# A change to a kernel

A Trainium2 kernel in raw Bass. Each change is traced through the code before it is run; then its result is given, and at the end why.

## The inputs

From the reference program:

~~~python
kernel_name = 'mk_vit_tower_d4_tok_img768_r4_236d19'
~~~

The reference program's inputs, by name, type and shape:

~~~text
x: float32 [16, 3, 96, 96]
L0_tok_W: float32 [768, 192]
L0_tok_b: float32 [192]
L0_attn_w_qkv: float32 [576, 192]
L0_attn_b_qkv: float32 [576]
L0_attn_w_proj: float32 [192, 192]
L0_attn_b_proj: float32 [192]
L0_ffn_w_gate: float32 [192, 16]
L0_ffn_expert_bias: float32 [16]
L0_ffn_wg: float32 [16, 192, 384]
L0_ffn_wu: float32 [16, 192, 384]
L0_ffn_wd: float32 [16, 384, 192]
L0_ffn_swg: float32 [192, 384]
L0_ffn_swu: float32 [192, 384]
L0_ffn_swd: float32 [384, 192]
L1_attn_Wq: float32 [192, 192]
L1_attn_bq: float32 [192]
L1_attn_Wk: float32 [192, 192]
L1_attn_bk: float32 [192]
L1_attn_Wv: float32 [192, 192]
L1_attn_bv: float32 [192]
L1_ffn_wq: float32 [192, 192]
L1_ffn_bq: float32 [192]
L1_ffn_wk: float32 [192, 192]
L1_ffn_bk: float32 [192]
L1_ffn_wv: float32 [192, 192]
L1_ffn_bv: float32 [192]
L1_ffn_wo: float32 [192, 192]
L1_ffn_bo: float32 [192]
L1_ffn_ln1_g: float32 [192]
L1_ffn_ln1_b: float32 [192]
L1_ffn_ln2_g: float32 [192]
L1_ffn_ln2_b: float32 [192]
L1_ffn_fc1_w: float32 [768, 192]
L1_ffn_fc1_b: float32 [768]
L1_ffn_fc2_w: float32 [192, 768]
L1_ffn_fc2_b: float32 [192]
L1_ffn_r_ln_g: float32 [192]
L1_ffn_r_ln_b: float32 [192]
L1_ffn_r_in_w: float32 [128, 192]
L1_ffn_r_in_b: float32 [128]
L1_ffn_r_o1_w: float32 [128, 256]
L1_ffn_r_o1_b: float32 [128]
L1_ffn_r_o2_w: float32 [64, 128]
L1_ffn_r_o2_b: float32 [64]
L1_ffn_r_o3_w: float32 [4, 64]
L1_ffn_r_o3_b: float32 [4]
L1_ffn_lra_down: float32 [3, 64, 192]
L1_ffn_lra_up: float32 [3, 192, 64]
L2_attn_A: float32 [192, 16]
L2_attn_W_delta: float32 [192, 192]
L2_attn_delta_bias: float32 [192]
L2_attn_W_B: float32 [3072, 192]
L2_attn_W_C: float32 [3072, 192]
L2_ffn_Wg: float32 [128, 192]
L2_ffn_e_bias: float32 [128]
L2_ffn_W_gate_up: float32 [128, 192, 928]
L2_ffn_W_down: float32 [128, 464, 192]
L2_ffn_Wsg: float32 [192, 928]
L2_ffn_Wsu: float32 [192, 928]
L2_ffn_Wsd: float32 [928, 192]
L3_attn_W_qkv: float32 [192, 576]
L3_attn_b_qkv: float32 [576]
L3_attn_W_proj: float32 [192, 192]
L3_attn_b_proj: float32 [192]
L3_ffn_gate_w: float32 [192, 16]
L3_ffn_gate_b: float32 [16]
L3_ffn_fc1_w: float32 [16, 192, 384]
L3_ffn_fc1_b: float32 [16, 384]
L3_ffn_ln_w: float32 [16, 384]
L3_ffn_ln_b: float32 [16, 384]
L3_ffn_fc2_w: float32 [16, 384, 192]
L3_ffn_fc2_b: float32 [16, 192]
~~~

## The kernel

This version passes the check below. Parts that the changes do not touch are left out, as marked.

~~~python
from contextlib import ExitStack
import numpy as np
import concourse.bass as bass
from concourse import mybir
F32 = mybir.dt.float32
F32R = mybir.dt.float32r
U32 = mybir.dt.uint32
BF16 = mybir.dt.bfloat16
ALU = mybir.AluOpType
ACT = mybir.ActivationFunctionType
AX = mybir.AxisListType
IMAGES, SEQ, DIM = 16, 36, 192
TOKENS = IMAGES * SEQ
Q = 96
HALF = TOKENS // 2
PATCH_K = 6
PAIR = 2 * SEQ
PAIRS = TOKENS // PAIR
TILE = 96
TILES = TOKENS // TILE
HEADS, HEAD_DIM = 12, 16
# ... lines 22 to 28 left out
ZEROS = 6
SETS = 2
EPS = 1e-5
R = 128
MOE = {
    "L0": dict(experts=16, top=2, pairs=2, cap=TOKENS, width=384, chunks=3, group=3, between=(2, 1, 1, 1, 0)),
    "L2": dict(experts=128, top=6, pairs=6, cap=192, width=464, chunks=4, group=4, between=(5, 1, 1, 2, 1)),
    "L3": dict(experts=16, top=3, pairs=4, cap=TOKENS, width=384, chunks=3, group=5),
}
for _m in MOE.values():
    _steps = -(-((TOKENS * _m["pairs"] + _m["experts"] * (R - 1)) // R) // STEP)
# ... lines 40 to 46 stand in the diff
              ("levels", 128, 5), ("levels_cap", 128, 5), ("vtok", TILE, TILES * 8), ("apart", PAIR, PAIR),
              ("same", PAIR, PAIR), ("headmask", 128, 3)],
    "tok": [("tokW", 128, PATCH_K * DIM), ("tokb", Q, 2)],
    "L0a": [("l0qkv", Q, 6 * DIM), ("l0qkvb", Q, 6), ("l0proj", Q, 2 * DIM), ("l0projb", Q, 2),
            ("L0gate", Q, 32), ("L0gateb", TILE, 16)],
# ... lines 52 to 65 left out
class Tower:
    def __init__(self, nc, ctx, dram):
# ... lines 68 to 74 left out
        self.zero = ctx.enter_context(nc.sbuf_tensor("zero", [128, ZEROS * DIM], F32))
        self.unread = ctx.enter_context(nc.sbuf_tensor("unread", [128, 64], F32))
        self.table_loads = 0
        self.zeroed = ctx.enter_context(nc.semaphore("rows_zeroed"))
        self.p, self.full, self.packed = {}, {}, {}
        for g, items in GROUPS.items():
            t = self.packed[g] = ctx.enter_context(nc.sbuf_tensor(f"par_{g}", [128, WIDTHS[g]], F32))
            at = 0
            for name, parts, n in items:
                self.p[name] = t[0:parts, at:at + n]
                self.full[name] = t[:, at:at + n]
# ... lines 86 to 92 stand in the diff
        self.shared_in = {k: ctx.enter_context(nc.semaphore(f"shared_in_{k}")) for k in ("L0", "L2")}
        spent = self.packed["L1f"]
        n1, n2 = dram["L2s1"].shape[1], dram["L2s2"].shape[1]
        self.shared_L2 = spent[:, 0:n1], spent[:, n1:n1 + n2]
    def pair(self, i):
# ... lines 98 to 112 left out
def spread(ap, axis, n):
    a = ap.unsqueeze(axis)
    shape = list(a.shape)
    shape[axis] = n
    return a.broadcast_to(shape)
def chained(eng, sem):
    count = [0]
    def link(ins):
        count[0] += 1
        ins.then_inc(sem, 1)
        eng.wait_ge(sem, count[0])
    return link
def load_all(T):
    nc = T.nc
    with ExitStack() as ctx:
# ... lines 128 to 130 left out
        products = T.sem("tok_products")
# ... lines 132 to 134 left out
        def _(sp):
            sp.dma_start(T.packed["tok"][:, :], T.dram["tok"]).then_inc(T.loaded["tok"], 16)
            sp.dma_start(wtok[:, 0:3, :], T.dram["patches"][:, 0:3, :]).then_inc(patches_in, 16)
            sp.dma_start(wtok[:, 3:6, :], T.dram["patches"][:, 3:6, :]).then_inc(patches_in, 16)
            for g in GROUPS:
                if g != "tok":
                    sp.dma_start(T.packed[g][:, :], T.dram[g]).then_inc(T.loaded[g], 16)
# ... lines 142 to 148 stand in the diff
        @block.vector
        def _(dve):
            dve.memset(T.zero[:, :], 0.0).then_inc(zero_ready, 1)
            dve.memset(T.x_full[Q:128, :, :], 0.0)
# ... lines 153 to 158 stand in the diff
            pe.wait_ge(patches_in, 32)
            for u in range(4):
                m, s = u // 2, HALF * (u % 2)
                for k in range(PATCH_K):
                    mm = pe.matmul(T.bank[u][0:Q, 0:HALF], W[:, k, Q * m:Q * m + Q], wtok[:, k, s:s + HALF],
                                   start=(k == 0), stop=(k == PATCH_K - 1))
                mm.then_inc(products, 1)
        @block.scalar
        def _(act):
            for u in range(4):
                m, s = u // 2, HALF * (u % 2)
                act.wait_ge(products, u + 1)
# ... lines 171 to 175 left out
def layer_norm(T, name, x, out, meanwhile=None, on_pool=None, affine=(), func=None):
    nc = T.nc
    HT = TILES // 2
# ... lines 179 to 263 left out
def linear(T, name, outs, terms, lhsT, rhs, by_act=None, by_dve=None, size=Q, after=None, on_pool=None):
# ... lines 265 to 268 left out
    with ExitStack() as ctx:
        products = T.sem(f"{name}_products")
# ... lines 271 to 274 left out
        def _(pe):
            for u, (m, at) in enumerate(units):
# ... lines 277 to 284 left out
                mm.then_inc(products, 1)
        @block.scalar
        def _(act):
            for u, (m, at) in enumerate(units):
                if on_act[u]:
                    act.wait_ge(products, u + 1)
                    by_act(m, at, T.bank[u % 8][0:sizes[m], 0:HALF]).then_inc(act_took, 1)
        @block.vector
        def _(dve):
            for u, (m, at) in enumerate(units):
                if not on_act[u]:
                    dve.wait_ge(products, u + 1)
# ... lines 297 to 306 left out
def values_by_token(T, name, x, w, v, group, bias=None, clear=None):
    nc = T.nc
    units = TOKENS // group // 2
    with ExitStack() as ctx:
        products = T.sem(f"{name}_products")
# ... lines 312 to 319 left out
        def _(pe):
            for u in range(units):
# ... lines 322 to 328 left out
                mm.then_inc(products, 1)
        @block.vector
        def _(dve):
            if clear is not None:
                dve.wait_ge(cleared, 1)
            for u in range(units):
                dve.wait_ge(products, u + 1)
                got = cols(T.bank[u % 8][0:group, 0:2 * DIM], 2)
                if bias is None:
                    dve.tensor_copy(v[:, 2 * u:2 * u + 2, :], got).then_inc(taken, 1)
                else:
                    dve.tensor_tensor(v[:, 2 * u:2 * u + 2, :], got, spread(bias, 1, 2), ALU.add).then_inc(taken, 1)
def wide_attention(T, name, qk, v, softmax_scale, linear_scale, take):
    nc = T.nc
    per = PAIRS // 2
    with ExitStack() as ctx:
# ... lines 345 to 351 left out
        step = sem("dve_step")
# ... lines 353 to 379 left out
        def _(dve):
            link = chained(dve, step)
            for g in range(2):
                dve.wait_ge(scored, g + 1)
                got = cols(T.bank[g][0:PAIR, 0:PAIR * per], per)
                part = sm[:, per * g:per * g + per, :]
                top = mx[:, per * g:per * g + per]
                if softmax_scale:
                    link(dve.tensor_tensor(part, got, spread(T.p["apart"], 1, per), ALU.add))
                    link(dve.tensor_reduce(top, part, AX.X, ALU.max))
                    dve.tensor_tensor(part, part, spread(top, 2, PAIR), ALU.subtract).then_inc(lowered, 1)
                else:
                    dve.scalar_tensor_tensor(probs_t[:, per * g:per * g + per, :], got, linear_scale,
                                             spread(T.p["same"], 1, per), ALU.mult, ALU.mult).then_inc(turned_in, 1)
            if softmax_scale:
                for g in range(2):
# ... lines 396 to 400 left out
                    dve.tensor_tensor(part, part, spread(tot, 2, PAIR), ALU.mult).then_inc(probs, 1)
# ... lines 402 to 416 left out
def head_attention(T, name, qk, v, vb, att, sparse):
# ... lines 418 to 423 left out
    with ExitStack() as ctx:
        def sb(what, shape, dt=F32):
            return ctx.enter_context(nc.sbuf_tensor(f"{name}_{what}", shape, dt))
# ... lines 427 to 447 left out
        def _(pe):
            pe.wait_ge(spread_q, 2 * H3)
            for g in range(BATCHES):
                for i in range(PER):
                    b = PER * g + i
                    for c in range(2):
                        for half in range(2):
                            rows = slice(TALL * half, TALL * half + 3 * HEAD_DIM)
# ... lines 456 to 498 left out
        def _(act):
# ... lines 500 to 515 left out
            def take_turned(g):
                for i in range(0, PER, 2):
                    act.wait_ge(turned, 2 * g + i // 2 + 1)
                    got = T.bank[2 * (g % 2) + i // 2][:, 0:4 * ROWS].rearrange("p (b c h q) -> p b c h q", b=2, c=2, h=H3)
                    act.copy(pt[:, PER * g + i:PER * g + i + 2, :, :, :], got).then_inc(pt_in, 1)
# ... lines 521 to 543 left out
        def _(dve):
# ... lines 545 to 548 left out
            def lower(g):
# ... lines 550 to 553 left out
                if sparse:
                    for i in n:
                        ins = dve.max(top8[:, i, :], sc[:, i, :])
                    link(ins)
                    for i in n:
                        ins = dve.match_replace(kept[:, i, :], top8[:, i, :], sc[:, i, :], -3.0e38)
                    link(ins)
                    for i in n:
                        ins = dve.max(next8[:, i, :], kept[:, i, :])
# ... lines 563 to 569 left out
                dve.tensor_tensor(part, part, spread(top, 2, SEQ), ALU.subtract).then_inc(lowered, 1)
            def normalize(g):
# ... lines 572 to 578 left out
                dve.tensor_tensor(part, part, spread(tot, 2, SEQ), ALU.mult).then_inc(probs, 1)
# ... lines 580 to 587 left out
def values_by_head(T, name, x, w, v):
    nc = T.nc
    units = IMAGES // 2
    with ExitStack() as ctx:
        products = T.sem(f"{name}_products")
# ... lines 593 to 605 left out
        def _(dve):
            for u in range(units):
                dve.wait_ge(products, u + 1)
                got = cols(T.bank[u][0:SEQ, 0:2 * DIM], 2).rearrange("p b (i a d) -> p b i a d", i=6, a=2)
                to = v[0:SEQ, 2 * u:2 * u + 2, :].rearrange("p b (i a d) -> p b i a d", i=6, a=2)
                dve.tensor_copy(to[:, :, :, 0, :], got[:, :, :, 0, :]).then_inc(dve_took, 1)
        @block.scalar
        def _(act):
            for u in range(units):
                act.wait_ge(dve_took, u + 1)
                got = cols(T.bank[u][0:SEQ, 0:2 * DIM], 2).rearrange("p b (i a d) -> p b i a d", i=6, a=2)
                to = v[64:64 + SEQ, 2 * u:2 * u + 2, :].rearrange("p b (i a d) -> p b i a d", i=6, a=2)
                act.copy(to[:, :, :, 1, :], got[:, :, :, 1, :]).then_inc(act_took, 1)
# ... lines 619 to 622 left out
def biased(T, out, bias, func=ACT.Identity):
# ... lines 624 to 653 left out
def layer1_block(T):
    nc, p = T.nc, T.p
    with ExitStack() as outer:
# ... lines 657 to 659 left out
        bits = outer.enter_context(nc.sbuf_tensor("b1_bits", [128, 2, TOKENS], F32))
# ... lines 661 to 663 left out
        with ExitStack() as ctx:
            def sb(what, shape):
                return ctx.enter_context(nc.sbuf_tensor(f"b1_{what}", shape, F32))
# ... lines 667 to 679 left out
            with nc.Block() as block:
                @block.vector
                def _(dve):
                    ev = e[:, 0, :].rearrange("p (b t) -> p b t", b=IMAGES)
                    dve.tensor_reduce(g[:, :], ev[:, :, 1:SEQ], AX.X, ALU.add).then_inc(summed, 1)
# ... lines 685 to 704 left out
        with ExitStack() as ctx:
            def sb(what, shape):
                return ctx.enter_context(nc.sbuf_tensor(f"b1_{what}", shape, F32))
# ... lines 708 to 721 left out
        with ExitStack() as ctx:
            def sb(what, shape):
                return ctx.enter_context(nc.sbuf_tensor(f"b1_{what}", shape, F32))
# ... lines 725 to 744 left out
        with ExitStack() as ctx:
            def sb(what, shape):
                return ctx.enter_context(nc.sbuf_tensor(f"b1_{what}", shape, F32))
# ... lines 748 to 759 left out
def add_unit(T, out, x):
    def add(m, at):
        return T.nc.gpsimd.tensor_tensor(out[:, m, at], out[:, m, at], x[:, m, at], ALU.add)
    return add
def selective_scan(T):
# ... lines 765 to 767 left out
    with ExitStack() as ctx:
        def sb(what, shape, dt=F32):
            return ctx.enter_context(nc.sbuf_tensor(f"ssm_{what}", shape, dt))
# ... lines 771 to 855 left out
        def _(act):
# ... lines 857 to 886 left out
            act.copy(cols(y_rest[:, :], 2), T.pair(REST_AT)[0:64, :, 0:HALF]).then_inc(y_out, 1)
        @block.gpsimd
        def _(pool):
# ... lines 890 to 897 left out
            for t in range(n_tiles):
# ... lines 899 to 903 left out
                pool.tensor_tensor(bx[t % NB][:, :], bsel[t % NB][:, :], xs[:, of(t), :], ALU.mult).then_inc(bx_made, 1)
# ... lines 905 to 907 left out
        def _(dve):
            dve.tensor_copy(x_top[64:128, :], T.zero[64:128, 0:TOKENS]).then_inc(x_split, 1)
            dve.reciprocal(inv_a[:, :], p["sA"])
            for j in range(2):
                dve.wait_ge(laid, j + 1)
                dve.tensor_copy(cols(xs[:, j, :], 2), T.pair(j)[:, :, 0:HALF]).then_inc(xs_in, 1)
# ... lines 914 to 926 left out
            dve.tensor_tensor(delta[:, :, :], relu[:, :, :], mag[:, :, :], ALU.add).then_inc(delta_made, 1)
            for t in range(n_tiles):
# ... lines 929 to 938 left out
                dve.tensor_tensor_scan(st[:, :], d[:, :], drive[t % NB][:, :], 0.0, ALU.mult, ALU.add).then_inc(scanned, 1)
# ... lines 940 to 946 left out
            dve.tensor_copy(cols(y_wide[:, :], 2), T.pair(WIDE_AT)[:, :, 0:HALF]).then_inc(y_out, 1)
# ... lines 948 to 952 left out
class Experts:
    def __init__(self, T, key, ctx):
        nc, m = T.nc, MOE[key]
        self.T, self.key, self.ctx = T, key, ctx
        self.E, self.K, self.B, self.C = m["experts"], m["pairs"], m["blocks"], m["chunks"]
# ... lines 958 to 961 left out
        self.x_rows, self.y_rows = T.x_rows[key], T.y_rows[key]
        self.plan = self.sb("plan", [1, self.B + 2], U32)
        self.idx = self.sb("idx", [R, self.B, 2], U32)
# ... lines 965 to 972 left out
    def sb(self, what, shape, dt=F32):
        return self.ctx.enter_context(self.T.nc.sbuf_tensor(f"{self.key}_{what}", shape, dt))
# ... lines 975 to 982 left out
class Shared:
    HID, RING = 6, 4
    def __init__(self, T, key, ctx):
        nc, m = T.nc, MOE[key]
        sb = lambda what, shape: ctx.enter_context(nc.sbuf_tensor(f"{key}_{what}", shape, F32))
        self.T, self.C = T, m["chunks"] * (2 if key == "L2" else 1)
# ... lines 989 to 998 left out
    def first(self, pe, s, bank, start, end):
        for u in range(start, end):
            f, part = u // 2, u % 2
            if u >= self.RING:
                pe.wait_ge(self.out, 2 * self.C * s + u - self.RING + 1)
# ... lines 1004 to 1008 left out
    def second(self, pe, s, bank):
        pe.wait_ge(self.hidden, self.C * (s + 1))
# ... lines 1011 to 1015 left out
    def take(self, act, s, bank):
        if s:
            act.wait_ge(self.down, 2)
        for u in range(2 * self.C):
            v = self.C * s + u // 2
            act.wait_ge(self.made, 2 * self.C * s + u + 1)
            got = self.T.bank[bank + u % self.RING][0:self.N, 0:HALF]
            if u % 2 == 0:
                if v >= self.HID:
                    act.wait_ge(self.hidden, v - self.HID + 1)
                act.activation(self.hid[:, v % self.HID, :], got, ACT.Silu).then_inc(self.out, 1)
            else:
                act.copy(self.up[:, u // 2, :], got).then_inc(self.out, 1)
    def products(self, eng, s, start, end):
        for f in range(start, end):
            v = self.C * s + f
            eng.wait_ge(self.out, 2 * v + 2)
            eng.tensor_tensor(self.up[:, f, :], self.hid[:, v % self.HID, :], self.up[:, f, :], ALU.mult).then_inc(self.hidden, 1)
    def add(self, dve, s, bank):
        for mo in range(2):
            at = slice(HALF * s, HALF * s + HALF)
            dve.wait_ge(self.down, 2 * s + mo + 1)
            dve.tensor_tensor(self.T.h[:, mo, at], self.T.h[:, mo, at], self.T.bank[bank + mo][0:Q, 0:HALF], ALU.add)\
                .then_inc(self.in_h, 1)
class Tail:
    def __init__(self, X, ctx, space):
        T, key = X.T, X.key
        self.X, self.T, self.K = X, T, X.K
        sb = lambda what, shape: ctx.enter_context(T.nc.sbuf_tensor(f"{key}_{what}", shape, F32))
        self.got = space[0:TILE, 0:TILES * X.K * DIM].rearrange("p (i k d) -> p i k d", i=TILES, k=X.K)
        self.acc = sb("acc", [TILE, TILES, DIM])
        self.summed_y = sb("sum_y", [TILE, TILES, DIM])
        self.all_stored = T.sem(f"{key}_all_stored")
# ... lines 1049 to 1055 stand in the diff
            sp.dma_start(self.got[:, at, :, :], rows[:, at, 0:self.K, :]).then_inc(self.fetched[half], 16)
    def dve(self, dve):
        T, K, got, acc, HT = self.T, self.K, self.got, self.acc, TILES // 2
        link = chained(dve, self.step)
        if self.X.shared:
            self.X.shared.products(dve, 1, 0, self.X.shared.C)
        for half in range(2):
            at = slice(HT * half, HT * half + HT)
            dve.wait_ge(self.fetched[half], 16)
            if K > 2:
                n = K // 2
                link(dve.tensor_tensor(got[:, at, 0:n, :], got[:, at, 0:n, :], got[:, at, n:K, :], ALU.add))
            ins = dve.tensor_tensor(acc[:, at, :], got[:, at, 0, :], got[:, at, 1, :], ALU.add)
            if K == 6:
                link(ins)
                ins = dve.tensor_tensor(acc[:, at, :], acc[:, at, :], got[:, at, 2, :], ALU.add)
            ins.then_inc(self.added, 1)
        if self.X.shared:
            self.X.shared.add(dve, 1, 4)
            dve.wait_ge(self.X.shared.in_h, 4)
# ... lines 1076 to 1086 left out
    def pe(self, pe):
        T, HT = self.T, TILES // 2
# ... lines 1089 to 1100 left out
def experts(T, key):
    with ExitStack() as ctx:
        X = Experts(T, key, ctx)
        X.shared = shared = None if key == "L3" else Shared(T, key, ctx)
        def meanwhile(sp):
            if key == "L0":
                sp.dma_start(shared.s1, T.dram["L0s1"]).then_inc(T.shared_in[key], 16)
                sp.dma_start(shared.s2, T.dram["L0s2"]).then_inc(T.shared_in[key], 16)
            sp.wait_ge(T.loaded[f"{key}a"], 16)
        layer_norm(T, f"{key}f_ln", T.h, T.xn, meanwhile, func=ACT.Sigmoid if key == "L2" else ACT.Exp)
        route(X)
        (run_normed_blocks if key == "L3" else run_blocks)(X)
def route(X):
    T, key = X.T, X.key
    nc, p = T.nc, T.p
    E, K, B, CAP = X.E, X.K, X.B, MOE[key]["cap"]
    HT, shared = TILES // 2, X.shared
    with ExitStack() as ctx:
        def sb(what, shape, dt=F32):
            return ctx.enter_context(nc.sbuf_tensor(f"{key}_{what}", shape, dt))
        sem = lambda what: T.sem(f"{key}_{what}")
        xrow = sb("xrow", [TILE, TILES, 256 + E])
        value = xrow[:, :, 256:256 + E]
        choice, marked = sb("choice", [TILE, TILES, E]), sb("marked", [TILE, TILES, E])
        best = sb("best", [TILE, TILES, 8])
        mask = sb("mask", [TILE, TILES, E], BF16)
        keep = sb("keep", [TILE, TILES, E]) if CAP < TOKENS else mask
        slot, slot8 = sb("slot", [TILE, TILES, E]), sb("slot8", [TILE, TILES, 8])
        slot_u, pos_u = sb("slot_u", [TILE, TILES, 8], U32), sb("pos_u", [TILE, TILES, 8], U32)
# ... lines 1130 to 1148 stand in the diff
        def _(sp):
# ... lines 1150 to 1156 stand in the diff
        @block.tensor
        def _(pe):
            for g in range(2):
                for j in range(HT):
                    i = HT * g + j
# ... lines 1162 to 1171 left out
            done = [0]
            def shared_units(n):
                end = min(done[0] + n, 2 * shared.C)
                for u in range(done[0], end):
                    if u == 0:
                        pe.wait_ge(shared.weights_in, 32)
                    if 1 <= u < shared.RING:
                        pe.wait_ge(xt_in, u)
                    shared.first(pe, 0, 4, u, u + 1)
# ... lines 1181 to 1189 left out
            for g in range(2):
                at = T.bank[g][0:TILE, 0:HT * E]
                pe.matmul(at, T.before_bf[0:TILE, 0:TILE], mask[:, HT * g:HT * g + HT, :], start=True, stop=False)
                for i in range(HT * g + HT - 1):
                    first = max(i + 1, HT * g) - HT * g
                    last = i == HT * g + HT - 2
                    mm = pe.matmul(at[:, E * first:HT * E], T.ones_bf[0:TILE, 0:TILE], spread(mask[:, i, :], 1, HT - first),
                                   start=False, stop=last and not one_group)
                mm.then_inc(located, 1)
            if shared:
# ... lines 1200 to 1203 left out
            for g in range(2):
                if not one_group:
                    pe.wait_ge(kept, g + 1)
                pe.matmul(T.bank[g][0:TILE, 0:HT * E], nblk[:, 0:1].broadcast_to([E, TILE]),
                          spread(p["before_r"][0:E, 0:E], 1, HT), start=False, stop=True, skip_group_check=not one_group)\
                    .then_inc(started, 1)
            if shared:
                shared_units(between[2])
            pe.wait_ge(compared, 1)
            pe.matmul(T.bank[2][0:1, 8:8 + B], p["ones"][0:E, 0:1], past[:, :], start=True, stop=True).then_inc(planned, 1)
            if shared:
# ... lines 1215 to 1220 stand in the diff
                mm.then_inc(pairs_used, 1)
                if shared:
                    shared_units(between[4])
            if shared:
                shared_units(2 * shared.C)
                shared.second(pe, 0, 4)
            else:
                pe.wait_ge(picks, 1)
# ... lines 1229 to 1232 left out
                mm.then_inc(picks_turned, 1)
                pe.wait_ge(picks_in, 2)
                for u in range(4):
                    mo, s = u // 2, u % 2
                    pe.matmul(T.bank[4 + u][0:Q, 0:HALF], p["L3b2"][:, Q * mo:Q * mo + Q], b2_of[:, HALF * s:HALF * s + HALF],
                              start=True, stop=True).then_inc(b2_made, 1)
        @block.scalar
        def _(act):
            if key == "L2":
# ... lines 1242 to 1245 left out
            for u in range(TILES // 2):
                act.wait_ge(x_turned, u + 1)
                act.copy(xrow[:, 2 * u:2 * u + 2, 0:DIM], cols(T.bank[5 + u][0:TILE, 0:2 * DIM], 2)).then_inc(xt_in, 1)
            if key != "L2":
# ... lines 1250 to 1252 left out
            if shared:
                shared.take(act, 0, 4)
            else:
                act.wait_ge(picks_turned, 1)
                for s in range(2):
                    act.copy(b2_of[:, HALF * s:HALF * s + HALF], T.bank[4 + s][0:E, 0:HALF]).then_inc(picks_in, 1)
                T.load_table(ACT.Gelu)
        @block.gpsimd
# ... lines 1261 to 1268 stand in the diff
            pool.wait_ge(x_stored, 16)
            pool.wait_ge(T.zeroed, 16 * (len(MOE) + TILES))
            for j in range(STEP):
                X.gather(pool, j)
        @block.vector
        def _(dve):
            link = chained(dve, step)
            gate_bias = p[f"{key}gateb"]
            for g in range(2):
                at = slice(HT * g, HT * g + HT)
                if key == "L2":
                    dve.wait_ge(valued, g + 1)
                    ins = dve.tensor_tensor(choice[:, at, :], value[:, at, :], spread(gate_bias, 1, HT), ALU.add)
                else:
                    dve.wait_ge(logits_made, g + 1)
                    ins = dve.tensor_tensor(choice[:, at, :], cols(T.bank[g][0:TILE, 0:HT * E], HT), spread(gate_bias, 1, HT), ALU.add)
                link(ins)
            if key == "L3":
                link(dve.memset(choice[:, :, 0:1], -1.0e9))
            for i in range(TILES):
                ins = dve.max(best[:, i, :], choice[:, i, :])
            link(ins)
            if key != "L2":
# ... lines 1292 to 1301 left out
            for i in range(TILES):
                ins = dve.match_replace(marked[:, i, :], best[:, i, :], choice[:, i, :], -3.0e38)
            link(ins)
            ins = dve.tensor_tensor(mask[:, :, :], marked[:, :, :], choice[:, :, :], ALU.not_equal)
            if key == "L3":
                link(ins)
                ins = dve.memset(mask[:, :, 0:1], 1.0)
            ins.then_inc(masked, 1)
# ... lines 1310 to 1313 left out
            dve.tensor_reduce(nblk[:, :], over[:, :], AX.X, ALU.add).then_inc(blocks_known, 1)
            if CAP < TOKENS:
                for g in range(2):
                    at = slice(HT * g, HT * g + HT)
                    dve.wait_ge(located, g + 1)
                    dve.scalar_tensor_tensor(keep[:, at, :], cols(T.bank[g][0:TILE, 0:HT * E], HT), float(CAP), mask[:, at, :],
                                             ALU.is_lt, ALU.mult).then_inc(kept, 1)
                dve.wait_ge(kept, 2)
            dve.wait_ge(ends_made, 1)
            dve.tensor_copy(X.plan[0:1, B:B + 1], T.bank[2][0:1, 2:3]).then_inc(plan_known, 1)
            link(dve.tensor_copy(ends[:, :], T.bank[2][0:E, 1:2]))
            dve.tensor_scalar(past[:, :], p["iota"][0:E, 0:B], ends[:, 0:1], None, ALU.is_ge).then_inc(compared, 1)
            for g in range(2):
                at = slice(HT * g, HT * g + HT)
                dve.wait_ge(started, g + 1)
                ins = dve.scalar_tensor_tensor(slot[:, at, :], cols(T.bank[g][0:TILE, 0:HT * E], HT), float(R), keep[:, at, :],
                                               ALU.add, ALU.mult)
                link(ins)
            for i in range(TILES):
                ins = dve.max(slot8[:, i, :], slot[:, i, :])
            link(ins)
            dve.wait_ge(planned, 1)
# ... lines 1336 to 1359 stand in the diff
                if key == "L2":
                    link(dve.tensor_scalar(stat[:, :], stat[:, :], 1e-20, 0.4, ALU.add, ALU.mult))
                dve.reciprocal(X.norm[:, :], stat[:, :])
            else:
                link(dve.reciprocal(X.norm[:, :], stat[:, :]))
                link(dve.tensor_tensor(picked[:, :, :], value[:, :, :], mask[:, :, :], ALU.mult))
                dve.tensor_tensor(picked[:, :, :], picked[:, :, :], spread(X.norm[:, :], 2, E), ALU.mult).then_inc(picks, 1)
            if shared:
                shared.add(dve, 0, 4)
            else:
                for u in range(4):
                    mo, s = u // 2, u % 2
                    at = slice(HALF * s, HALF * s + HALF)
                    dve.wait_ge(b2_made, u + 1)
                    dve.tensor_tensor(T.h[:, mo, at], T.h[:, mo, at], T.bank[4 + u][0:Q, 0:HALF], ALU.add)
def run_blocks(X):
    T, key = X.T, X.key
    nc, p = T.nc, T.p
    B, I, C, N, E, group = X.B, X.I, X.C, X.N, X.E, X.group
# ... lines 1379 to 1381 left out
    with ExitStack() as ctx:
        def sb(what, shape, n=STEP):
            return [ctx.enter_context(nc.sbuf_tensor(f"{key}_{what}{j}", shape, F32)) for j in range(n)]
# ... lines 1385 to 1388 left out
        X.w1, X.w2 = w1, w2
# ... lines 1390 to 1423 left out
        def _(pool):
            for h in range(SETS):
                pool.dma_start(first[0:1, h:h + 1], T.dram["const"][0:1, 0:1]).then_inc(stored[h], 16)
            def step(r, q, s):
# ... lines 1428 to 1437 left out
                pool.tensor_copy(X.rows_in[1 - h][:, :], X.idx[:, bass.ds((q + 1) * STEP, STEP), 0]).then_inc(X.idx_in, 1)
# ... lines 1439 to 1442 left out
                pool.tensor_copy(rows_out[h][:, :], X.idx[:, bass.ds(q * STEP, STEP), 1]).then_inc(out_known, 1)
# ... lines 1444 to 1501 left out
        def _(act):
            def step(r, q, s):
                def silu(j):
                    act.wait_ge(gate, q * STEP + j + 1)
                    act.activation(hid[j][:, :, :], cols(gate_bank[j % 2][0:N, 0:C * R], C), ACT.Silu).then_inc(acted, 1)
# ... lines 1507 to 1538 left out
def run_normed_blocks(X):
    T, key = X.T, X.key
    nc, p = T.nc, T.p
    B, I, C, N, E, group = X.B, X.I, X.C, X.N, X.E, X.group
# ... lines 1543 to 1545 left out
    with ExitStack() as ctx:
        def sb(what, shape, n=STEP):
            return [ctx.enter_context(nc.sbuf_tensor(f"{key}_{what}{j}", shape, F32)) for j in range(n)]
# ... lines 1549 to 1552 left out
        X.w1, X.w2 = w1, w2
# ... lines 1554 to 1595 left out
        def _(pool):
# ... lines 1597 to 1600 left out
            def step(r, q, s):
                h = s // STEP
                pool.wait_ge(y_in, q * STEP + STEP)
                pool.tensor_copy(X.rows_in[1 - h][:, :], X.idx[:, bass.ds((q + 1) * STEP, STEP), 0]).then_inc(X.idx_in, 1)
# ... lines 1605 to 1609 left out
                pool.tensor_copy(rows_out[h][:, :], X.idx[:, bass.ds(q * STEP, STEP), 1]).then_inc(out_known, 1)
                pool.wait_ge(out_known, q + 1)
                for j in range(STEP):
                    pool.wait_ge(squared, q * STEP + j + 1)
                    pool.sem_inc(noted, 1)
                    pool.tensor_scalar(inv[j][:, :], squares[j][:, :], 1.0 / I, EPS, ALU.mult, ALU.add).then_inc(pool_seen, 1)
# ... lines 1616 to 1690 left out
        def _(dve):
# ... lines 1692 to 1694 left out
            def step(r, q, s):
                def low(j):
                    dve.wait_ge(acted, q * STEP + j + 1)
                    dve.tensor_scalar(low_mean[j][:, :], total[j][:, :], -1.0 / I, None, ALU.mult).then_inc(lowered, 1)
# ... lines 1699 to 1702 left out
                def affine(j):
                    dve.wait_ge(turned_back, q * STEP + j + 1)
                    for f in range(C):
                        gain = C * DIM + f
                        ins = dve.tensor_scalar(act_out[j][:, f, :], other[j][:, R * f:R * f + R], w2[s + j][:, gain:gain + 1],
                                                w2[s + j][:, gain + C:gain + C + 1], ALU.mult, ALU.add)
                    ins.then_inc(hidden, 1)
# ... lines 1710 to 1721 left out
def layer3_attention(T):
    nc, p = T.nc, T.p
    with ExitStack() as ctx:
        def sb(what, shape):
            return ctx.enter_context(nc.sbuf_tensor(f"a3_{what}", shape, F32))
# ... lines 1727 to 1763 left out
def build(nc, dram, stages=STAGES):
    with ExitStack() as ctx:
        T = Tower(nc, ctx, dram)
# ... lines 1767 to 1770 left out
        for s in stages:
            if s in plain:
                def meanwhile(sp):
                    sp.wait_ge(T.loaded[s], 16)
                    if s == "L2a":
                        for to, name in zip(T.shared_L2, ("L2s1", "L2s2")):
                            sp.dma_start(to, T.dram[name]).then_inc(T.shared_in["L2"], 16)
# ... lines 1778 to 1781 left out
            elif s.endswith("f"):
                experts(T, s[:2])
# ... lines 1784 to 1787 left out
def vec(*bs):
    return np.concatenate([b.reshape(-1, Q).T for b in bs], axis=1)
def chunks(w, n):
    return w.reshape(-1, n, w.shape[1]).transpose(1, 0, 2).reshape(n, -1)
def constants():
    i = np.arange(128)
    pair = np.arange(PAIR) // SEQ
    same = (pair[:, None] == pair[None, :])
    q, t, k = np.meshgrid(np.arange(TILE), np.arange(TILES), np.arange(8), indexing="ij")
    b = np.arange(MAX_BLOCKS)
    return {
        "ident": np.eye(128), "ones": np.ones((128, 128)), "mean192": np.full((Q, Q), 1 / DIM),
        "before": i[:, None] < i[None, :], "upto": i[:, None] <= i[None, :], "before_r": R * (i[:, None] < i[None, :]),
        "iota": np.broadcast_to(b, (128, MAX_BLOCKS)), "iota_r": np.broadcast_to(R * (b + 1), (128, MAX_BLOCKS)),
# ... lines 1802 to 1808 stand in the diff
def scan_channels():
    d, n = np.zeros((SCAN_TILES, 128), int), np.zeros((SCAN_TILES, 128), int)
    lane = np.arange(128)
    for t in range(SCAN_TILES):
        pair, r = t // 3, t % 3
        d[t] = lane if r < 2 else 128 + lane % 64
        n[t] = 2 * pair + (r if r < 2 else lane // 64)
    return d, n
def by_threes(w):
    w = w.reshape(w.shape[0], 4, 3 * HEAD_DIM)
    return np.concatenate([w, np.zeros((w.shape[0], 4, 16), w.dtype)], axis=2).reshape(w.shape[0], -1)
def layout(x):
    in_pairs = np.arange(DIM).reshape(2, 2, 3, HEAD_DIM).transpose(0, 2, 1, 3).reshape(-1)
    def rows(b, n):
        return np.broadcast_to(b.reshape(1, -1), (n, b.size))
    f = constants()
    f.update(tokW=chunks(x["L0_tok_W"], 128), tokb=vec(x["L0_tok_b"]),
             l0qkv=fm(x["L0_attn_w_qkv"].T), l0qkvb=vec(x["L0_attn_b_qkv"]), l0proj=fm(x["L0_attn_w_proj"].T),
             l0projb=vec(x["L0_attn_b_proj"]), L0gate=fm(x["L0_ffn_w_gate"]), L0gateb=rows(x["L0_ffn_expert_bias"], TILE),
             l1q=fm(x["L1_attn_Wq"].T), l1k=fm(x["L1_attn_Wk"].T), l1v=fm(x["L1_attn_Wv"].T),
             l1qkb=vec(x["L1_attn_bq"], x["L1_attn_bk"]), l1vb=rows(x["L1_attn_bv"], PAIR))
# ... lines 1830 to 1897 left out
~~~

## The check

Each version is built for the chip and then run in the instruction-level simulator with its race detector on. The run must end, and the outputs must be finite and agree with the reference within bounds. A version can fail by a data race, a semaphore race, a deadlock, NaN or inf, wrong values, a read of memory that it has not written, or a refusal by the build. The simulator fills memory that was never written with NaN and refuses most reads of bytes that still belong to an earlier tile. The race detector takes semaphore waits and drains, with what follows from them, as order. Queue order serves between TensorE's matmuls and transposes, except in the row-tile case below; on another engine it does not order a compute instruction's write after an earlier compute instruction's read, whatever the distance. It also counts as data races, when nothing orders them, two engines on one PSUM bank and 32-partition quadrant, reads included; two matmuls from different row tiles of one tiling mode into one bank and quadrant; and two Pool instructions in which different Q7 cores both read or both write the same 16 partitions, the cores being counted from each operand's start partition. A wait on an engine's compute instruction covers its earlier compute instructions. Most reads of SBUF or PSUM bytes last written under another tensor's name are refused, padding included.

## Change 1, to the kernel above

~~~diff
--- before.py
+++ after.py
@@ -40,7 +40,7 @@
     _m["groups"] = -(-_steps // (SETS * _m["group"]))
     _m["blocks"] = STEP * (SETS * _m["group"] * _m["groups"] + 1)
 MAX_BLOCKS = max(_m["blocks"] for _m in MOE.values())
-SPARE = 8 * (TOKENS + 1)
+SPARE = 8 * R * (TILES + 1)
 GROUPS = {
     "const": [("ident", 128, 128), ("ones", 128, 128), ("mean192", Q, Q), ("before", 128, 128), ("upto", 128, 128),
               ("before_r", 128, 128), ("iota", 128, MAX_BLOCKS), ("iota_r", 128, MAX_BLOCKS), ("trash", 128, MAX_BLOCKS),
@@ -86,7 +86,8 @@
                 at += n
         self.ones_bf = ctx.enter_context(nc.sbuf_tensor("ones_bf", [128, 128], BF16))
         self.before_bf = ctx.enter_context(nc.sbuf_tensor("before_bf", [128, 128], BF16))
-        self.x_rows = {k: nc.dram_tensor(f"x_rows_{k}", [1 + TOKENS, 256 + m["experts"]], F32, kind="Internal").ap()
+        self.iota_bf = ctx.enter_context(nc.sbuf_tensor("iota_bf", [128, MAX_BLOCKS], BF16))
+        self.x_rows = {k: nc.dram_tensor(f"x_rows_{k}", [R * (TILES + 1), 256 + m["experts"]], F32, kind="Internal").ap()
                        for k, m in MOE.items()}
         self.y_rows = {k: nc.dram_tensor(f"y_rows_{k}", [SPARE + R * m["blocks"], DIM], F32, kind="Internal").ap()
                        for k, m in MOE.items()}
@@ -142,7 +143,7 @@
             sp.wait_ge(zero_ready, 1)
             for k, m in MOE.items():
                 sp.dma_start(T.x_rows[k][0:1, :], T.zero[0:1, 0:256 + m["experts"]]).then_inc(T.zeroed, 16)
-            rows = T.y_rows["L2"][8:8 + 8 * TOKENS, :].rearrange("(i p k) d -> p i k d", p=TILE, k=8)
+            rows = T.y_rows["L2"][8 * R:SPARE, :].rearrange("(i p k) d -> p i k d", p=R, k=8)[0:TILE]
             for i in range(TILES):
                 sp.dma_start(rows[:, i, 0:6, :], cols(T.zero[0:TILE, 0:6 * DIM], 6)).then_inc(T.zeroed, 16)
             sp.wait_ge(T.loaded["const"], 16)
@@ -153,6 +154,7 @@
             dve.wait_ge(T.loaded["const"], 16)
             dve.tensor_copy(T.ones_bf[:, :], T.p["ones"])
             dve.tensor_copy(T.before_bf[:, :], T.p["before"])
+            dve.tensor_copy(T.iota_bf[:, :], T.p["iota_r"])
         @block.tensor
         def _(pe):
             pe.wait_ge(T.loaded["tok"], 16)
@@ -1049,7 +1051,7 @@
         self.fetched = [T.sem(f"{key}_fetched{i}") for i in range(2)]
         self.added, self.scaled, self.turned, self.step = (T.sem(f"{key}_{x}") for x in ("added", "y_scaled", "y_turned", "sum_step"))
     def sp(self, sp):
-        rows = self.X.y_rows[8:8 + 8 * TOKENS, :].rearrange("(i p k) d -> p i k d", p=TILE, k=8)
+        rows = self.X.y_rows[8 * R:SPARE, :].rearrange("(i p k) d -> p i k d", p=R, k=8)[0:TILE]
         sp.wait_ge(self.all_stored, 1)
         for half in range(2):
             at = slice(TILES // 2 * half, TILES // 2 * half + TILES // 2)
@@ -1130,19 +1132,20 @@
         pos, base = sb("pos", [TILE, TILES, 8]), sb("base", [TILE, TILES, 8])
         over, nblk, ends = sb("over", [E, 5]), sb("nblk", [E, 1]), sb("ends", [E, 1])
         past = sb("past", [E, B])
-        at_row = [sb(f"at_row{i}", [TILE, K, R]) for i in range(2)]
-        at_block = [sb(f"at_block{i}", [TILE, K, B]) for i in range(2)]
-        spare, where_u = sb("spare", [R, B]), sb("where_u", [R, B], U32)
+        at_row = [sb(f"at_row{i}", [TILE, K, R], BF16) for i in range(2)]
+        at_block = [sb(f"at_block{i}", [TILE, K, B], BF16) for i in range(2)]
+        code, spare, y_row = sb("code", [R, B]), sb("spare", [R, B]), sb("y_row", [R, B])
+        lane, tile, pair = (sb(x, [R, B], U32) for x in ("lane", "tile", "pair"))
         picked = sb("picked", [TILE, TILES, E])
         stat = sb("stat", [TILE, TILES])
         if not shared:
             b2_of = sb("b2_of", [E, TOKENS])
         (logits_made, x_turned, xt_in, valued, chosen, lowered, masked, counted, located, kept, blocks_known, ends_made,
          started, compared, planned, plan_known, paired, pairs_used, indexed, table_known, x_doubled, x_stored, step,
-         b2_made, picks, picks_turned, picks_in) = map(
+         b2_made, picks, picks_turned, picks_in, positions, rows_marked) = map(
             sem, ("logits_made", "x_turned", "xt_in", "valued", "chosen", "lowered", "masked", "counted", "located", "kept",
                   "blocks_known", "ends_made", "started", "compared", "planned", "plan_known", "paired", "pairs_used",
-                  "indexed", "table_known", "x_doubled", "x_stored", "dve_step", "b2_made", "picks", "picks_turned", "picks_in"))
+                  "indexed", "table_known", "x_doubled", "x_stored", "dve_step", "b2_made", "picks", "picks_turned", "picks_in", "positions", "rows_marked"))
         block = ctx.enter_context(nc.Block())
         w = cols(p[f"{key}gate"], 2)
         @block.sync
@@ -1150,7 +1153,7 @@
             sp.wait_ge(xt_in, TILES // 2)
             sp.wait_ge(x_doubled, 1)
             sp.wait_ge(valued, 2)
-            sp.dma_start(X.x_rows[1:1 + TOKENS, :].rearrange("(i p) d -> p i d", p=TILE), xrow[:, :, :]).then_inc(x_stored, 16)
+            sp.dma_start(X.x_rows[R:, :].rearrange("(i p) d -> p i d", p=R)[0:TILE], xrow[:, :, :]).then_inc(x_stored, 16)
             sp.wait_ge(plan_known, 2)
             for j in range(STEP):
                 X.load(sp, j, j)
@@ -1215,6 +1218,7 @@
                 shared_units(between[3])
             for i in range(TILES):
                 pe.wait_ge(paired, i + 1)
+                pe.wait_ge(rows_marked, i + 1)
                 for k in range(K):
                     mm = pe.matmul(T.bank[3][0:R, 0:B], at_row[i % 2][:, k, :], at_block[i % 2][:, k, :],
                                    start=(i == 0 and k == 0), stop=(i == TILES - 1 and k == K - 1))
@@ -1261,8 +1265,20 @@
         def _(pool):
             pool.wait_ge(xt_in, TILES // 2)
             pool.tensor_copy(xrow[:, :, DIM:256], xrow[:, :, 128:DIM]).then_inc(x_doubled, 1)
+            early = shared.C // 2 if shared else 0
             if shared:
-                shared.products(pool, 0, 0, shared.C)
+                shared.products(pool, 0, 0, early)
+            pool.wait_ge(positions, 1)
+            for i in range(TILES):
+                if i >= 2:
+                    pool.wait_ge(pairs_used, i - 1)
+                pool.tensor_tensor(at_row[i % 2][:, :, :], spread(p["iota"][0:TILE, 0:R], 1, K),
+                                   pos[:, i, 0:K].unsqueeze(2).broadcast_to([TILE, K, R]), ALU.is_equal).then_inc(rows_marked, 1)
+                if shared and i % 2:
+                    done = early + i // 2
+                    shared.products(pool, 0, done, min(done + 1, shared.C))
+            if shared:
+                shared.products(pool, 0, min(early + TILES // 2, shared.C), shared.C)
             pool.wait_ge(table_known, 1)
             pool.tensor_copy(X.rows_in[0][:, :], X.idx[:, 0:STEP, 0]).then_inc(X.idx_in, 1)
             pool.wait_ge(X.idx_in, 1)
@@ -1336,24 +1352,28 @@
             dve.tensor_scalar(X.plan[0:1, 0:B], T.bank[2][0:1, 8:8 + B], float(E - 1), None, ALU.min).then_inc(plan_known, 1)
             link(dve.tensor_copy(slot_u[:, :, :], slot8[:, :, :]))
             link(dve.tensor_scalar(pos_u[:, :, :], slot_u[:, :, :], R - 1, None, ALU.bitwise_and))
-            link(dve.tensor_copy(pos[:, :, :], pos_u[:, :, :]))
+            dve.tensor_copy(pos[:, :, :], pos_u[:, :, :]).then_inc(positions, 1)
+            dve.wait_ge(positions, 1)
             link(dve.tensor_tensor(base[:, :, :], slot8[:, :, :], pos[:, :, :], ALU.subtract))
             vtok = cols(p["vtok"], TILES)
             for i in range(TILES):
                 if i >= 2:
                     dve.wait_ge(pairs_used, i - 1)
-                dve.tensor_tensor(at_row[i % 2][:, :, :], spread(p["iota"][0:TILE, 0:R], 1, K),
-                                  pos[:, i, 0:K].unsqueeze(2).broadcast_to([TILE, K, R]), ALU.is_equal)
                 for k in range(K):
-                    ins = dve.tensor_scalar(at_block[i % 2][:, k, :], p["iota_r"][0:TILE, 0:B], base[:, i, k:k + 1],
+                    ins = dve.tensor_scalar(at_block[i % 2][:, k, :], T.iota_bf[0:TILE, 0:B], base[:, i, k:k + 1],
                                             vtok[:, i, k:k + 1], ALU.is_equal, ALU.mult)
                 ins.then_inc(paired, 1)
             dve.wait_ge(pairs_used, TILES)
             got = T.bank[3][0:R, 0:B]
-            link(dve.tensor_copy(where_u[:, :], got))
-            link(dve.scalar_tensor_tensor(spare[:, :], got, 0.0, p["trash"][:, 0:B], ALU.is_equal, ALU.mult))
-            link(dve.tensor_scalar(X.idx[:, :, 0], where_u[:, :], 3, None, ALU.logical_shift_right))
-            dve.tensor_tensor(X.idx[:, :, 1], spare[:, :], got, ALU.add).then_inc(table_known, 1)
+            link(dve.tensor_copy(code[:, :], got))
+            bits = code.bitcast(U32)
+            dve.tensor_scalar(lane[:, :], bits[:, :], 16, R - 1, ALU.logical_shift_right, ALU.bitwise_and)
+            dve.tensor_scalar(tile[:, :], bits[:, :], 19, 7 * R, ALU.logical_shift_right, ALU.bitwise_and)
+            link(dve.tensor_scalar(pair[:, :], bits[:, :], 23, 7, ALU.logical_shift_right, ALU.bitwise_and))
+            link(dve.tensor_tensor(X.idx[:, :, 0], lane[:, :], tile[:, :], ALU.add))
+            dve.scalar_tensor_tensor(spare[:, :], code[:, :], 0.0, p["trash"][:, 0:B], ALU.is_equal, ALU.mult)
+            link(dve.scalar_tensor_tensor(y_row[:, :], X.idx[:, :, 0], 8.0, pair[:, :], ALU.mult, ALU.add))
+            dve.tensor_tensor(X.idx[:, :, 1], spare[:, :], y_row[:, :], ALU.add).then_inc(table_known, 1)
             if key != "L3":
                 link(dve.tensor_tensor(picked[:, :, :], value[:, :, :], mask[:, :, :], ALU.mult))
                 link(dve.tensor_reduce(stat[:, :], picked[:, :, :], AX.X, ALU.add))
@@ -1802,7 +1822,7 @@
         "trash": SPARE + R * b[None, :] + i[:, None],
         "levels": np.broadcast_to(R * np.arange(5), (128, 5)),
         "levels_cap": np.broadcast_to([0, R, TOKENS, TOKENS, TOKENS], (128, 5)),
-        "vtok": (8 * (TILE * t + q + 1) + k).reshape(TILE, -1),
+        "vtok": ((128.0 + q) * 2.0 ** (8 * (t + 1) + k - 6)).reshape(TILE, -1),
         "apart": np.where(same, 0.0, -1.0e30), "same": same,
         "headmask": (i[:, None] % 64) // HEAD_DIM == np.arange(3)[None, :],
     }
~~~

### Trace

1. Diff in order.
- `SPARE` goes from 8*(576+1) to 8*128*7 = 7168.
- A new bf16 table `iota_bf` is added, and `x_rows` grows to 896 rows.
- The zeroing of `y_rows` and the fetch in `Tail.sp` use a stride of 128 tokens per tile, sliced to 96.
- One DVE copy fills `iota_bf`.
- `at_row` and `at_block` become bf16. `where_u` goes; `code`, `y_row`, `lane`, `tile`, `pair` arrive. Semaphores `positions` and `rows_marked` are added.
- The store of `xrow` uses the 128 stride.
- PE waits on `rows_marked` before each tile's pairing matmuls into bank 3.
- Pool takes over the `at_row` compares and interleaves `shared.products` with them.
- DVE loses the `at_row` compare and decodes the index from float bits.
- `vtok` becomes (128+q)*2^(8(t+1)+k-6).

2. Is the new code exact? 128+q runs from 128 to 223, which fits the 8 significant bits of bf16. The biased exponent is 7 + 8(t+1) + k - 6 + 127 = 8(t+1) + k + 128. Bits 16..22 hold q, bits 23..25 hold k, and bits 26..28 hold t+1 (1..6). `>>16 & 127` gives q; `>>19 & 896` gives 128(t+1); `>>23 & 7` gives k. The largest biased exponent is 48+7+128 = 183, so nothing overflows. Each slot holds one pair, so bank 3 sums one value with zeros.

3. Do the rows agree? idx0 = 128(t+1)+q, and the store writes `X.x_rows[R:, :]` as (i p), so token q of tile t sits at 128+128t+q. y_row = 8*idx0+k, and `y_rows[8 * R:SPARE]` gives 1024+8(128i+p)+k, the same number. An empty slot has code 0, so idx0 = 0 (the zeroed row) and y = `trash`, which starts at SPARE. The padding rows are never named by an index. The bounds used in `X.gather` are not printed.

4. Is `iota_bf` exact? It holds 128(b+1), exact in bf16 up to b+1 = 256. L2 needs ceil((3456+16256)/128) = 154 blocks before rounding; `STEP` is not printed, but values of 1, 2, 4 and 8 give 161, 162, 164 and 200 blocks. The scalars `base` and `vtok` are both fp32, meeting the Trainium skill's statement that two [P,1] scalars share a dtype.

5. DVE order in the decode: `code` is linked; `lane` and `tile` are unlinked, but the link on `pair` covers them. idx0 is linked before `y_row` reads it, and the link on `y_row` covers `spare`. The wait on `positions` replaces the removed link before `base`. These reads are ordered. Whether `code.bitcast` exists on the handle cannot be settled from the printed lines.

6. Are `at_row` and `at_block` overwritten early? For i >= 2 both Pool and DVE wait `pairs_used >= i-1`, which covers the matmuls of tile i-2 on the same buffer. PE waits on both `paired` and `rows_marked`. All Pool operands printed here start at partition 0. No overwrite is possible.

7. Space in `route`: L2 saves 2*6*128*2 = 3072 bytes in `at_row` and about 3.9 KB in `at_block`, and adds four [R,B] tables, about 2.6 KB. Growth elsewhere is `iota_bf`, a few hundred bytes; the total cannot be formed.

8. Can Pool now block on products that PE has not fed? Product f waits `eng.wait_ge(self.out, 2 * v + 2)`, so units 0..2f+1 must have been issued by PE and taken by ACT. PE issues units by `shared_units(between[...])`. For entries 0 and 1 the calls lie in left-out lines; entries 2, 3 and 4 are printed.

9. L2 by hand: C = 4*2 = 8, 16 units, `between=(5, 1, 1, 2, 1)`. With one call each, 9 units precede the loop. `early` = 4 needs units 0..7: issued. Pool at i=1 does product 4, needing unit 9: PE issues it after tile 0. At i=3, product 5 needs unit 11, issued after tile 2, which is already marked. At i=5, product 6 needs unit 13, after tile 4, marked. Product 7 needs unit 15, from the flush after the loop, by which time all six rows are marked. ACT's hidden wait at v=6 needs one product, long done. L2 runs through.

10. L0 by hand: `chunks=3`, so C = 3, with 6 units, `between=(2, 1, 1, 1, 0)`. Before the loop 2+1+1+1 = 5 units, numbers 0..4. In the loop `shared_units(between[4])` is `shared_units(0)`: nothing. Unit 5 is issued only by `shared_units(2 * shared.C)` after the loop.
- Pool: `early` = 1, product 0 needs out >= 2: met.
- i=0 marks row 0. i=1 marks row 1, then product 1 needs out >= 4: met by units 0..3.
- i=2 marks row 2 after `pairs_used >= 1`.
- i=3 marks row 3, then `done = 1 + 1 = 2` and `products(pool, 0, 2, 3)` waits out >= 6.
- `out` stands at 5, because unit 5 is not issued.
- PE: tiles 0..3 pass; at i=4 `pe.wait_ge(rows_marked, i + 1)` wants 5 and `rows_marked` is 4. Pool would mark row 4 only after product 2.
PE waits on Pool, Pool on ACT's sixth take, and ACT on PE's unit 5. The cycle closes; DVE then stalls at `pairs_used` too.

11. Could the hidden calls issue more? A double call of entry 0 would give L0 seven, capped at 6, and break the cycle. The printed numbers speak for single calls: L2 gives 9+6 = 15 of 16 and L0 5 of 6, each leaving exactly one unit for the flush. The old kernel tolerated this, since its Pool held all products before the table and PE's loop did not wait on Pool.

12. Weighing: encoding, addressing and buffer reuse hold. The fault is the cycle in L0's routing, fixed by counts and independent of timing, met in the first expert layer. The left-out call sites and the handle's `bitcast` remain the uncertainty. The forecast is a deadlock, with Pool stuck on `out >= 6` and PE on `rows_marked >= 5`.

Verdict before the run: it deadlocks (chance of passing: 9 in 100).

### Result

The version was refused by the build.

~~~text
AssertionError: tensor_tensor on nc.gpsimd: is_equal with in0 dt.float32, in1 dt.float32 and out dt.bfloat16 has no Pool-engine datapath: with a floating-point out the Pool engine runs only pow, or add, subtract and mult on floating-point inputs (neuron-cc: NCC_IBIR766 "the Pool engine only supports pow/add/subtract/mult for float TensorTensor", or NCC_IXCG966 / NCC_IXCG083 when in0 is a 32- or 64-bit integer); use nc.vector.tensor_tensor
  line 1803, in build: experts(T, s[:2])
  line 1113, in experts: route(X)
  line 1264, in route: @block.gpsimd
  line 1275, in _: pool.tensor_tensor(at_row[i % 2][:, :, :], spread(p["iota"][0:TILE, 0:R], 1, K),
~~~

## Trying a fix

The build refuses the `at_row` compare that the change moved to Pool: `is_equal`, float32 inputs, bfloat16 out. By the message, a Pool tensor_tensor with a floating-point out runs only pow, or add, subtract and mult on floating-point inputs; the bfloat16 dtype is not itself the bar. To leave the work on Pool, the repair must compare without that form. `tensor_scalar` takes `pos[:, i, k:k + 1]` as a per-partition scalar, one instruction per pair, and the last of the K raises `rows_marked`. The other printed Pool tensor_tensor calls use ADD or MULT. Step 10's cycle would come next: L0's final product wants `out` at 6 while PE has issued 5 units. Setting `between[4]` to 1 issues unit 5 after tile 0 and keeps the interleave.

~~~diff
--- before.py
+++ after.py
@@ -32,5 +32,5 @@
 R = 128
 MOE = {
-    "L0": dict(experts=16, top=2, pairs=2, cap=TOKENS, width=384, chunks=3, group=3, between=(2, 1, 1, 1, 0)),
+    "L0": dict(experts=16, top=2, pairs=2, cap=TOKENS, width=384, chunks=3, group=3, between=(2, 1, 1, 1, 1)),
     "L2": dict(experts=128, top=6, pairs=6, cap=192, width=464, chunks=4, group=4, between=(5, 1, 1, 2, 1)),
     "L3": dict(experts=16, top=3, pairs=4, cap=TOKENS, width=384, chunks=3, group=5),
@@ -1273,6 +1273,8 @@
                 if i >= 2:
                     pool.wait_ge(pairs_used, i - 1)
-                pool.tensor_tensor(at_row[i % 2][:, :, :], spread(p["iota"][0:TILE, 0:R], 1, K),
-                                   pos[:, i, 0:K].unsqueeze(2).broadcast_to([TILE, K, R]), ALU.is_equal).then_inc(rows_marked, 1)
+                for k in range(K):
+                    ins = pool.tensor_scalar(at_row[i % 2][:, k, :], p["iota"][0:TILE, 0:R], pos[:, i, k:k + 1],
+                                             None, ALU.is_equal)
+                ins.then_inc(rows_marked, 1)
                 if shared and i % 2:
                     done = early + i // 2
~~~

The refused form is gone, and `rows_marked` still rises once per tile, after all K slices. All slices start at partition 0, so the core mapping stays the same. In L0 unit 5 is issued after tile 0, before Pool asks for `out` at 6. The main risk is that Pool refuses `is_equal` in `tensor_scalar` too. The handle's `bitcast`, the space total and the left-out gather bounds were hidden by the refusal and stay open. A pass is somewhat likelier than not. Chance of passing: 66 in 100.

The patched version passed the check.

The run confirms that Pool takes `ALU.is_equal` as `tensor_scalar` with a bfloat16 output, so the patch cures the fault; the patched version was not run on a chip. It gives up the single compare per tile for K slices. "PE has issued 5 units" is a guess at left-out call sites. No run tested the `between` edit alone, so neither the cycle nor its need is shown.

## Why change 1 failed

What decides the case is the pairing of engine, instruction form, operation and output type: a float `is_equal` has a Pool path as `tensor_scalar` but none as `tensor_tensor`. The first half comes from the passing run, the second from the build's message. The refusal comes while instructions are made, before any semaphore order is examined. Before the change the compare stood on DVE, and that protected it.

On a chip. The build refuses this version, so no program exists and nothing reaches a chip.

The trace in hindsight. What step 6 states holds, but it stopped short. It took up the Pool writer of `at_row`, asked only about buffer reuse and start partitions, and left open whether Pool can run `ALU.is_equal` in a `tensor_tensor` with a float output. Step 1 had recorded "Pool takes over the `at_row` compares", and no later step tested the operation. The forecast of step 12 and the verdict were false: they named a deadlock where the build refused, and step 12's list of uncertainties left out the Pool operation. The printed code held a warning: the other printed Pool `tensor_tensor` calls use `ALU.add` or `ALU.mult`, and the removed line stood on DVE.

The cycle of steps 8 to 10 remains unproven. It rests on the left-out call sites, as step 11 said, and would come only after the build. The patched version keeps PE's wait on `rows_marked` and Pool's interleaved products, but it also raises the last entry of L0's `between` to 1, so its pass does not tell whether the cycle was real.

To carry over. When an elementwise instruction moves from VectorE to Pool, check its instruction form and ALU operation together with the input and output dtypes before tracing any waits: here a float `is_equal` had no Pool datapath as `tensor_tensor` but was accepted as `tensor_scalar`, while the float `add` and `mult` already on Pool were accepted as `tensor_tensor`.
